# A change to a kernel

A Trainium2 kernel in Tile for eight cores. Each change is traced through the code before it is run; then its result is given, and at the end why.

## The reference

~~~python
import numpy as np
import jax
import jax.numpy as jnp
def _softmax(x, axis=-1):
    return jax.nn.softmax(x, axis=axis)
def _gelu(x):
    return jax.nn.gelu(x, approximate=True)
def _silu(x):
    return jax.nn.silu(x)
def _sigmoid(x):
    return jax.nn.sigmoid(x)
def _layernorm(x, axis=-1, eps=1e-05):
    m = jnp.mean(x, axis=axis, keepdims=True)
    v = jnp.var(x, axis=axis, keepdims=True)
    return (x - m) / jnp.sqrt(v + eps)
def _scatter_add(tgt, idx, src, axis=0):
    return tgt.at[idx].add(src)
def _segment_sum(src, seg, n):
    return jax.ops.segment_sum(src, seg, n)
kernel_name = 'mk_seq_preln_d1_jaxref_r8_1acb8f'
def setup_float32(seed: int=0):
    np.random.seed(seed)
    _w = jnp.asarray
    def _L0_attn_setup():
        import math
        import jax, jax.numpy as jnp
        import numpy as np
        NUM_HEADS = 32
        HIDDEN = 512
        HEAD_DIM = HIDDEN // NUM_HEADS
        NEG_INF = -1e+30
        def _alibi_slopes(n: int) -> jnp.ndarray:
            cp2 = 2 ** math.floor(math.log2(n))
            base = 2.0 ** (-2.0 ** (-(math.log2(cp2) - 3)))
            slopes = base ** np.arange(1, cp2 + 1, dtype=np.float64)
            if cp2 != n:
                extra_base = 2.0 ** (-2.0 ** (-(math.log2(2 * cp2) - 3)))
                rem = min(cp2, n - cp2)
                extra = extra_base ** np.arange(1, 1 + 2 * rem, 2, dtype=np.float64)
                slopes = np.concatenate([slopes, extra])
            return jnp.asarray(slopes, dtype=jnp.float32)
        key = jax.random.key(0)
        k1, k2, k3 = jax.random.split(key, 3)
        B, S = (2, 256)
        hidden_states = jax.random.normal(k1, (B, S, HIDDEN), dtype=jnp.float32)
        Wqkv = jax.random.normal(k2, (HIDDEN, NUM_HEADS * HEAD_DIM + 2 * HEAD_DIM), dtype=jnp.float32) * 0.02
        Wo = jax.random.normal(k3, (HIDDEN, HIDDEN), dtype=jnp.float32) * 0.02
        return {'hidden_states': hidden_states, 'Wqkv': Wqkv, 'Wo': Wo}
    _L0_attn_in = _L0_attn_setup()
    def _L0_ffn_setup():
        import jax, jax.numpy as jnp
        import numpy as np
        BATCH, TOK, DIM, OUT = (4, 256, 512, 512)
        E, R, TOP_K = (8, 16, 2)
        SCALING = 16.0 / R
        key = jax.random.key(0)
        ks = jax.random.split(key, 6)
        return {'x': jax.random.normal(ks[0], (BATCH, TOK, DIM), dtype=jnp.float32), 'W_base': jax.random.normal(ks[1], (OUT, DIM), dtype=jnp.float32) / np.sqrt(DIM), 'b_base': jax.random.normal(ks[2], (OUT,), dtype=jnp.float32) * 0.01, 'W_gate': jax.random.normal(ks[3], (E, DIM), dtype=jnp.float32) * 0.01, 'A': jax.random.normal(ks[4], (E, R, DIM), dtype=jnp.float32) / np.sqrt(DIM), 'B': jax.random.normal(ks[5], (OUT, OUT // OUT * R * 0 + R), dtype=jnp.float32)[None].repeat(E, 0) * 0.0 + jax.random.normal(ks[5], (E, OUT, R), dtype=jnp.float32) * 0.02}
    _L0_ffn_in = _L0_ffn_setup()
    _d = {'L0_attn_hidden_states': _L0_attn_in['hidden_states'], 'L0_attn_Wqkv': _L0_attn_in['Wqkv'], 'L0_attn_Wo': _L0_attn_in['Wo'], 'L0_ffn_W_base': _L0_ffn_in['W_base'], 'L0_ffn_b_base': _L0_ffn_in['b_base'], 'L0_ffn_W_gate': _L0_ffn_in['W_gate'], 'L0_ffn_A': _L0_ffn_in['A'], 'L0_ffn_B': _L0_ffn_in['B']}
    _x0 = _d['L0_attn_hidden_states']
    _d['L0_attn_hidden_states'] = jax.random.normal(jax.random.fold_in(jax.random.key(0), 1), (2, 1024, 512), dtype=_x0.dtype)
    del _x0
    return _d
def reference_float32(L0_attn_hidden_states, L0_attn_Wqkv, L0_attn_Wo, L0_ffn_W_base, L0_ffn_b_base, L0_ffn_W_gate, L0_ffn_A, L0_ffn_B):
    def _L0_attn_ref(hidden_states, Wqkv, Wo):
        import math
        import jax, jax.numpy as jnp
        import numpy as np
        NUM_HEADS = 32
        HIDDEN = 512
        HEAD_DIM = HIDDEN // NUM_HEADS
        NEG_INF = -1e+30
        def _alibi_slopes(n: int) -> jnp.ndarray:
            cp2 = 2 ** math.floor(math.log2(n))
            base = 2.0 ** (-2.0 ** (-(math.log2(cp2) - 3)))
            slopes = base ** np.arange(1, cp2 + 1, dtype=np.float64)
            if cp2 != n:
                extra_base = 2.0 ** (-2.0 ** (-(math.log2(2 * cp2) - 3)))
                rem = min(cp2, n - cp2)
                extra = extra_base ** np.arange(1, 1 + 2 * rem, 2, dtype=np.float64)
                slopes = np.concatenate([slopes, extra])
            return jnp.asarray(slopes, dtype=jnp.float32)
        B, S, H = hidden_states.shape
        nH, d = (NUM_HEADS, HEAD_DIM)
        scale = d ** (-0.5)
        qkv = hidden_states @ Wqkv
        q = qkv[..., :nH * d].reshape(B, S, nH, d)
        k = qkv[..., nH * d:nH * d + d]
        v = qkv[..., nH * d + d:]
        scores = jnp.einsum('bqhd,bkd->bhqk', q, k) * scale
        pos_q = jnp.arange(S)[:, None]
        pos_k = jnp.arange(S)[None, :]
        slopes = _alibi_slopes(nH)
        alibi = slopes[:, None, None] * (pos_k - pos_q).astype(jnp.float32)
        causal = pos_k <= pos_q
        scores = jnp.where(causal[None, None], scores + alibi[None], NEG_INF)
        probs = jax.nn.softmax(scores, axis=-1)
        attn = jnp.einsum('bhqk,bkd->bqhd', probs, v).reshape(B, S, H)
        return attn @ Wo
    def _L0_ffn_ref(x, W_base, b_base, W_gate, A, B):
        import jax, jax.numpy as jnp
        import numpy as np
        BATCH, TOK, DIM, OUT = (4, 256, 512, 512)
        E, R, TOP_K = (8, 16, 2)
        SCALING = 16.0 / R
        result = jnp.einsum('bnd,od->bno', x, W_base) + b_base
        logits = jnp.einsum('bnd,ed->bne', x, W_gate)
        probs = jax.nn.softmax(logits.astype(jnp.float32), axis=-1)
        top_p, top_i = jax.lax.top_k(probs, TOP_K)
        top_p = top_p / jnp.sum(top_p, axis=-1, keepdims=True)
        top_p = top_p.astype(x.dtype)
        route_w = jnp.sum(jax.nn.one_hot(top_i, E, dtype=x.dtype) * top_p[..., None], axis=-2)
        h = jnp.einsum('bnd,erd->bner', x, A)
        hw = h * route_w[..., None]
        delta = jnp.einsum('bner,eor->bno', hw, B)
        return result + delta * SCALING
    x = L0_attn_hidden_states
    x = x + _L0_attn_ref(_layernorm(x, axis=-1), L0_attn_Wqkv, L0_attn_Wo)
    x = x + _L0_ffn_ref(_layernorm(x, axis=-1), L0_ffn_W_base, L0_ffn_b_base, L0_ffn_W_gate, L0_ffn_A, L0_ffn_B)
    return x
_drawn_inputs = setup_float32
def setup_float32(seed=0):
    import zlib
    import numpy as np
    out = dict(_drawn_inputs(seed))
    spreads = {}
    factors = {'L0_ffn_b_base': 8.0}
    for name, (base, spread) in spreads.items():
        noise = np.random.default_rng([zlib.crc32(name.encode()), seed]).standard_normal(out[name].shape)
        drawn = base * np.exp(spread * noise) if base else spread * noise
        out[name] = jnp.asarray(drawn.astype(out[name].dtype))
    for name, factor in factors.items():
        out[name] = (out[name] * factor).astype(out[name].dtype)
    return out
def setup_inputs():
    return {k: jnp.asarray(v).astype(jnp.bfloat16) for k, v in setup_float32(0).items()}
def reference(**inputs):
    out = reference_float32(**{k: v.astype(jnp.float32) for k, v in inputs.items()})
    return jax.tree.map(lambda v: v.astype(jnp.bfloat16), out)
~~~

## The kernel

This version passes the check below.

~~~python
import numpy as np
import ml_dtypes
import concourse.bass as bass
import concourse.tile as tile
from concourse import mybir
BF = mybir.dt.bfloat16
F32 = mybir.dt.float32
U32 = mybir.dt.uint32
ACTF = mybir.ActivationFunctionType
OP = mybir.AluOpType
ENG = mybir.EngineType
AX = mybir.AxisListType
P = 128
NH, HD, D = 32, 16, 512
NKB = 8
def input_shard_spec():
    return {"L0_attn_hidden_states": ("core_a", None, None)}
def _tables():
    bf = ml_dtypes.bfloat16
    h = np.arange(1, NH + 1, dtype=np.float64)
    slopes = (2.0 ** (-h / 4.0)).astype(np.float32)
    s_hi = slopes.astype(bf).astype(np.float32)
    s_lo = (slopes - s_hi).astype(bf).astype(np.float32)
    aug = np.zeros((2, 16, P), np.float32)
    for t in range(4):
        for g in range(8):
            hh = 4 * g + t
            aug[1, g, 32 * t + 16] = s_hi[hh]
            aug[1, g, 32 * t + 17] = s_lo[hh]
            aug[1, g, 32 * t + 18] = s_hi[hh]
            aug[1, g, 32 * t + 19] = s_lo[hh]
            aug[0, g, 32 * t + 20] = -4.0 * slopes[hh]
        for b in range(8):
            aug[0, 8 + b, 32 * t + 16] = 1.0
            aug[0, 8 + b, 32 * t + 17] = 1.0
            aug[1, 8 + b, 32 * t + 18] = 128.0 * b
            aug[1, 8 + b, 32 * t + 19] = 128.0 * b
            aug[1, 8 + b, 32 * t + 20] = 1.0
    pos = np.zeros((2, 256), np.float32)
    pos[0] = np.arange(256)
    pos[1] = 1.0
    aug = np.concatenate([aug.reshape(2, 16 * P), pos], axis=1)
    m = np.zeros((4, P, 288), np.float32)
    for j in range(4):
        k = np.arange(P)[None, :]
        c = np.tile(np.arange(32), 4)[:, None]
        m[j, :, 0:128] = np.eye(P)
        m[j, :, 128:256] = np.where(4 * c + j >= k, 0.0, -1.0e30)
        m[j, :, 256:288] = np.tile(np.eye(32), (4, 1))
    return aug.astype(bf), m.astype(bf)
def kernel(tc, ins, outs):
    nc = tc.nc
    x = ins["L0_attn_hidden_states"]
    Wqkv = ins["L0_attn_Wqkv"]
    Wo = ins["L0_attn_Wo"]
    Wb = ins["L0_ffn_W_base"]
    bb = ins["L0_ffn_b_base"]
    Wg = ins["L0_ffn_W_gate"]
    A = ins["L0_ffn_A"]
    B = ins["L0_ffn_B"]
    out = outs[0]
    aug_np, m_np = _tables()
    aug_d = nc.inline_tensor(aug_np, name="tab_aug")
    m_d = nc.inline_tensor(m_np, name="tab_m")
    pid = nc.sync.partition_id()
    j = nc.sync.snap(pid % 4)
    with (
        tc.tile_pool(name="const", bufs=1) as cp,
        tc.tile_pool(name="work", bufs=3) as wp,
        tc.tile_pool(name="pt", bufs=6) as ptp,
        tc.tile_pool(name="ps_s", bufs=3, space=bass.MemoryType.PSUM) as pss,
        tc.tile_pool(name="ps_v", bufs=1, space=bass.MemoryType.PSUM) as psv,
        tc.tile_pool(name="ps_m", bufs=1, space=bass.MemoryType.PSUM) as psm,
    ):
        xq = [cp.tile([P, D], BF, name=f"xq{i}") for i in range(2)]
        xk = [cp.tile([P, D], BF, name=f"xk{i}") for i in range(NKB)]
        xv = x[0].rearrange("(i four) d -> i four d", four=4)
        tab = cp.tile([P, 288], BF, name="tab")
        aug = cp.tile([P, 18, P], BF, name="aug")
        wqkv = cp.tile([P, 4, 544], BF, name="wqkv")
        wo = cp.tile([P, 4, D], BF, name="wo")
        wb = cp.tile([P, 4, D], BF, name="wb")
        ag = cp.tile([P, D], BF, name="ag")
        wg = cp.tile([8, D], BF, name="wg")
        bt = cp.tile([P, 4, 8, 16], BF, name="bt")
        bias = cp.tile([P, D], BF, name="bias")
        wqp = cp.tile([P, 4, 32, 32], BF, name="wqp")
        wkp = cp.tile([P, 4, 4, 32], BF, name="wkp")
        VT = cp.tile([P, NKB, 32], BF, name="VT")
        nc.vector.memset(aug[:], 0.0)
        nc.sync.dma_start(out=xk[0][:], in_=x[0, 0:128, :])
        nc.scalar.dma_start(out=wqkv[:], in_=Wqkv[:, :].rearrange("(c p) n -> p c n", p=P))
        nc.sync.dma_start(out=xq[1][:], in_=xv[128:256, bass.ds(j, 1), :])
        nc.scalar.dma_start(out=aug[0:2].rearrange("p a b -> p (a b)"), in_=aug_d[:, :])
        nc.sync.dma_start(out=tab[:], in_=m_d[bass.ds(j, 1), :, :].rearrange("o p c -> p o c"))
        for kb in range(1, 8):
            nc.sync.dma_start(out=xk[kb][:], in_=x[0, kb * 128:(kb + 1) * 128, :])
        nc.sync.dma_start(out=xq[0][:], in_=xv[0:128, bass.ds(j, 1), :])
        nc.sync.dma_start(out=wb[:], in_=Wb[:, :].rearrange("(c p) n -> p c n", p=P))
        nc.sync.dma_start(out=ag[:], in_=A[:, :, :].rearrange("e r d -> (e r) d"))
        nc.sync.dma_start(out=wg[:], in_=Wg[:, :])
        nc.sync.dma_start(out=wo[:], in_=Wo[:, :].rearrange("(c p) n -> p c n", p=P))
        for oc in range(4):
            nc.sync.dma_start(out=bt[:, oc], in_=B[:, oc * 128:(oc + 1) * 128, :].rearrange("e p r -> p e r"))
        nc.sync.dma_start(out=bias[:], in_=bb[:].unsqueeze(0).broadcast_to((P, D)))
        ident, maskT, eye4 = tab[:, 0:128], tab[:, 128:256], tab[:, 256:288]
        pos = aug[:, 16:18].rearrange("p a b -> p (a b)")
        nc.vector.memset(wqp[:, :, 0:16, 16:32], 0.0)
        nc.vector.memset(wkp[:], 0.0)
        nc.vector.memset(VT[:], 0.0)
        nc.vector.memset(VT[:, :, 16:17], 1.0)
        neghalf = cp.tile([P, 1], F32, name="neghalf")
        nc.vector.memset(neghalf[:], -0.5)
        nc.gpsimd.memset(wqp[:, :, 16:32, 16:32], 0.0)
        iota8 = cp.tile([P, 8], F32, name="iota8")
        for e in range(8):
            nc.vector.memset(iota8[:, e:e + 1], float(e))
        wq3 = wqkv[:, :, 0:512].rearrange("p c (h d) -> p c h d", d=16)
        def ln_stats(src):
            st = wp.tile([P, 6], F32, tag="bnst", name="bnst")
            nc.vector.bn_stats(out=st[:], in_=src)
            mv = wp.tile([P, 2], F32, tag="bnmv", name="bnmv")
            nc.vector.bn_aggr(out=mv[:], in_=st[:])
            ve = wp.tile([P, 1], F32, tag="ve", name="ve")
            nc.gpsimd.tensor_scalar(out=ve[:], in0=mv[:, 1:2], scalar1=1e-5, scalar2=None, op0=OP.add)
            rs = wp.tile([P, 1], F32, tag="rs", name="rs")
            nc.gpsimd.tensor_tensor(out=rs[:], in0=ve[:], in1=neghalf[:], op=OP.pow)
            return mv, rs
        def layernorm(src, dst, eng):
            mv, rs = ln_stats(src)
            eng.tensor_scalar(out=dst, in0=src, scalar1=mv[:, 0:1], scalar2=rs[:], op0=OP.subtract, op1=OP.mult)
        KT = cp.tile([P, NKB, P], BF, name="KT")
        QT = cp.tile([P, 8, 256], BF, name="QT")
        xhk = [cp.tile([P, D], BF, name=f"xhk{i}") for i in range(NKB)]
        xhq = [cp.tile([P, D], BF, name=f"xhq{i}") for i in range(2)]
        xkT = {}
        xqT = [cp.tile([P, 4, P], BF, name=f"xqT{i}") for i in range(2)]
        def ps(pre, shape, dt):
            if pre:
                return pss.tile(shape, dt, tag="s", name="pm")
            return psm.tile(shape, dt, tag="m", name="pm")
        def transposed(src, dst, pre, eng=None):
            pt = ps(pre, [P, 4, P], BF)
            for c in range(4):
                nc.tensor.transpose(out=pt[:, c], in_=src[:, c * 128:(c + 1) * 128], identity=ident)
            if eng is None:
                nc.vector.tensor_copy(out=dst, in_=pt[:])
            else:
                eng.copy(out=dst, in_=pt[:])
        def kT(kb, pre=False):
            xkT[kb] = wp.tile([P, 4, P], BF, tag="xT", name="xT")
            transposed(xhk[kb], xkT[kb][:], pre)
        def kP(kb, pre=False):
            pk = ps(pre, [P, 160], F32)
            xT = xkT[kb]
            for c in range(4):
                nc.tensor.matmul(out=pk[:, 0:128], lhsT=wkp[:, c], rhs=xT[:, c], start=c == 0, stop=False, skip_group_check=True)
            nc.tensor.matmul(out=pk[:, 0:128], lhsT=aug[:, 8 + kb], rhs=pos[:, 0:128], start=False, stop=True, skip_group_check=True)
            for c in range(4):
                nc.tensor.matmul(out=pk[:, 128:144], lhsT=xT[:, c], rhs=wqkv[:, c, 528:544], start=c == 0, stop=c == 3, skip_group_check=True)
            nc.vector.tensor_copy(out=KT[:, kb], in_=pk[:, 0:128])
            nc.vector.tensor_copy(out=VT[:, kb, 0:16], in_=pk[:, 128:144])
        def qT(X, pre=False, eng=None):
            transposed(xhq[X], xqT[X][:], pre, eng)
        def qP(X, half, pre=False, eng=None):
            pq = ps(pre, [P, 4, P], F32)
            qs = slice(128 * X, 128 * X + 128)
            for gg in range(4):
                g = 4 * half + gg
                for c in range(4):
                    nc.tensor.matmul(out=pq[:, gg], lhsT=wqp[:, c, 4 * g:4 * g + 4], rhs=xqT[X][:, c], start=c == 0, stop=False, skip_group_check=True)
                nc.tensor.matmul(out=pq[:, gg], lhsT=aug[:, g], rhs=pos[:, qs], start=False, stop=True, skip_group_check=True)
            if eng is None:
                nc.vector.tensor_copy(out=QT[:, 4 * half:4 * half + 4, qs], in_=pq[:])
            else:
                eng.copy(out=QT[:, 4 * half:4 * half + 4, qs], in_=pq[:])
        PTd = {}
        for dk in range(1, 4):
            for n in range(2):
                PTd[dk, n] = cp.tile([P, 2, 4, P], BF, name=f"ptd{dk}_{n}")
        attn = [cp.tile([P, D], BF, name=f"attn{i}") for i in range(2)]
        def scores(X, half, kb):
            dk = kb - 4 * X
            off = 32 * dk if dk > 0 else 0
            w = 128 - off
            s = [pss.tile([P, 2, 512], F32, tag="s", name="s") for _ in range(2)]
            for t in range(4):
                nc.tensor.matmul(
                    out=s[t // 2][:, t % 2, 0:4 * w],
                    lhsT=KT[32 * t:32 * t + 32, kb],
                    rhs=QT[32 * t:32 * t + 32, 4 * half:4 * half + 4, 128 * X + off:128 * X + 128],
                    start=True, stop=dk < 0, skip_group_check=True)
            if dk >= 0:
                for t in range(4):
                    nc.tensor.matmul(
                        out=s[t // 2][:, t % 2, 0:4 * w].rearrange("p (g w) -> p g w", g=4)[:, :, 0:32],
                        lhsT=maskT[32 * t:32 * t + 32, :],
                        rhs=eye4[32 * t:32 * t + 32, :].unsqueeze(1).broadcast_to((32, 4, 32)),
                        start=False, stop=True, skip_group_check=True)
            pts = []
            for tp in range(2):
                if dk >= 1:
                    pt = PTd[dk, tp]
                else:
                    pt = ptp.tile([P, 2, 4, P], BF, tag="pt", name="pt")
                nc.scalar.activation(out=pt[:, :, :, off:], in_=s[tp][:, :, 0:4 * w].rearrange("p a (g w) -> p a g w", g=4), func=ACTF.Exp)
                pts.append(pt)
            return pts
        pvt = {}
        def pv(X, half, kb, pts, tp, first, last):
            if first and tp == 0:
                pvt[X, half] = psv.tile([P, 16, 32], F32, tag="pv", name="pv")
            acc = pvt[X, half]
            for tt in range(2):
                for gg in range(4):
                    nc.tensor.matmul(out=acc[:, 4 * gg + 2 * tp + tt], lhsT=pts[tp][:, tt, gg], rhs=VT[:, kb],
                                     start=first and tp == 0 and tt == 0 and gg == 0, stop=last, skip_group_check=True)
            if last and tp == 1:
                rc = wp.tile([P, 16, 1], F32, tag="rc", name="rc")
                nc.vector.reciprocal(out=rc[:], in_=acc[:, :, 16:17])
                nc.vector.tensor_tensor(out=attn[X][:, 256 * half:256 * half + 256].rearrange("p (h d) -> p h d", d=16),
                                        in0=acc[:, :, 0:16], in1=rc[:].broadcast_to((P, 16, 16)), op=OP.mult)
        wbT = cp.tile([P, 4, D], BF, name="wbT")
        agT = cp.tile([P, 4, 136], BF, name="agT")
        BT = cp.tile([P, D], BF, name="BT")
        wbc = cp.tile([P, 4, D], BF, name="wbc")
        agc = cp.tile([P, D], BF, name="agc")
        wgc = cp.tile([8, D], BF, name="wgc")
        def centre(src, dst, n):
            st = wp.tile([P, 6], F32, tag="bnst", name="bnst")
            nc.vector.bn_stats(out=st[0:n], in_=src)
            mv = wp.tile([P, 2], F32, tag="bnmv", name="bnmv")
            nc.vector.bn_aggr(out=mv[0:n], in_=st[0:n])
            nc.gpsimd.tensor_scalar(out=dst, in0=src, scalar1=mv[0:n, 0:1], scalar2=None, op0=OP.subtract)
        def wb_T(c):
            pt = ps(False, [P, 4, P], BF)
            for oc in range(4):
                nc.tensor.transpose(out=pt[:, oc], in_=wbc[:, oc, c * 128:(c + 1) * 128], identity=ident)
            nc.vector.tensor_copy(out=wbT[:, c], in_=pt[:].rearrange("p a b -> p (a b)"))
        def ag_T():
            pt = ps(False, [P, 4, 136], BF)
            for c in range(4):
                nc.tensor.transpose(out=pt[:, c, 0:128], in_=agc[:, c * 128:(c + 1) * 128], identity=ident)
            for c in range(4):
                nc.tensor.transpose(out=pt[:, c, 128:136], in_=wgc[:, c * 128:(c + 1) * 128], identity=ident[0:8, 0:8])
            nc.vector.tensor_copy(out=agT[:], in_=pt[:])
        def bt_T():
            pt = ps(False, [P, 4, P], BF)
            for oc in range(4):
                nc.tensor.transpose(out=pt[:, oc], in_=bt[:, oc].rearrange("p e r -> p (e r)"), identity=ident)
            nc.vector.tensor_copy(out=BT[:], in_=pt[:].rearrange("p a b -> p (a b)"))
        mine = [cp.tile([P, D], BF, name=f"mine{i}") for i in range(2)]
        def epilogue(X, pre):
            st = {}
            def e0():
                st["aT"] = wp.tile([P, 4, P], BF, tag="aT", name="aT")
                transposed(attn[X], st["aT"][:], pre)
            def e1():
                po = ps(pre, [P, D], F32)
                for c in range(4):
                    nc.tensor.matmul(out=po[:], lhsT=st["aT"][:, c], rhs=wo[:, c], start=c == 0, stop=c == 3)
                x1 = wp.tile([P, D], F32, tag="x1", name="x1")
                x1h = wp.tile([P, D], BF, tag="x1h", name="x1h")
                nc.vector.tensor_tensor(out=x1h[:], in0=po[:], in1=xq[X][:], op=OP.add)
                nc.vector.tensor_tensor(out=x1[:], in0=po[:], in1=xq[X][:], op=OP.add)
                st["x1h"], st["x1"] = x1h, x1
            def e2():
                st["yT"] = wp.tile([P, 4, P], BF, tag="yT", name="yT")
                transposed(st["x1h"], st["yT"][:], pre)
                st["mv"], st["rs"] = ln_stats(st["x1"][:])
                x1b = wp.tile([P, D], F32, tag="x1b", name="x1b")
                nc.gpsimd.tensor_tensor(out=x1b[:], in0=st["x1"][:], in1=bias[:], op=OP.add)
                st["x1b"] = x1b
            def e3():
                yT = st["yT"]
                ph = ps(pre, [P, 136], F32)
                for c in range(4):
                    nc.tensor.matmul(out=ph[:], lhsT=yT[:, c], rhs=agT[:, c], start=c == 0, stop=c == 3)
                hs = wp.tile([P, 136], F32, tag="hs", name="hs")
                nc.vector.tensor_copy(out=hs[:], in_=ph[:])
                lg = hs[:, 128:136]
                m8 = wp.tile([P, 8], F32, tag="m8", name="m8")
                nc.vector.max(out=m8[:], in_=lg)
                dd = wp.tile([P, 1], F32, tag="dd", name="dd")
                nc.vector.tensor_scalar(out=dd[:], in0=m8[:, 1:2], scalar1=m8[:, 0:1], scalar2=st["rs"][:], op0=OP.subtract, op1=OP.mult)
                ee = wp.tile([P, 1], F32, tag="ee", name="ee")
                nc.scalar.activation(out=ee[:], in_=dd[:], func=ACTF.Exp)
                ix = wp.tile([P, 8], U32, tag="ix", name="ix")
                nc.vector.max_index(out=ix[:], in_max=m8[:], in_values=lg)
                ixf = wp.tile([P, 2], F32, tag="ixf", name="ixf")
                nc.vector.tensor_copy(out=ixf[:], in_=ix[:, 0:2])
                o2 = wp.tile([P, 8], F32, tag="o2", name="o2")
                nc.vector.tensor_scalar(out=o2[:], in0=iota8[:], scalar1=ixf[:, 1:2], scalar2=ee[:], op0=OP.is_equal, op1=OP.mult)
                rw = wp.tile([P, 8, 1], F32, tag="rw", name="rw")
                nc.vector.scalar_tensor_tensor(out=rw[:], in0=iota8[:].unsqueeze(2), scalar=ixf[:, 0:1], in1=o2[:].unsqueeze(2), op0=OP.is_equal, op1=OP.add)
                e1 = wp.tile([P, 1], F32, tag="e1", name="e1")
                nc.vector.tensor_scalar(out=e1[:], in0=ee[:], scalar1=1.0, scalar2=None, op0=OP.add)
                w1 = wp.tile([P, 1], F32, tag="w1", name="w1")
                nc.vector.reciprocal(out=w1[:], in_=e1[:])
                hw = wp.tile([P, 128], BF, tag="hw", name="hw")
                nc.vector.scalar_tensor_tensor(out=hw[:].rearrange("p (e r) -> p e r", r=16), in0=hs[:, 0:128].rearrange("p (e r) -> p e r", r=16),
                                               scalar=w1[:], in1=rw[:].broadcast_to((P, 8, 16)), op0=OP.mult, op1=OP.mult)
                st["hw"] = hw
            def e4():
                pw = ps(pre, [P, P], BF)
                nc.tensor.transpose(out=pw[:], in_=st["hw"][:], identity=ident)
                st["hwT"] = wp.tile([P, P], BF, tag="hwT", name="hwT")
                nc.vector.tensor_copy(out=st["hwT"][:], in_=pw[:])
            def e5a():
                st["pf"] = ps(pre, [P, D], F32)
                for c in range(4):
                    nc.tensor.matmul(out=st["pf"][:], lhsT=st["yT"][:, c], rhs=wbT[:, c], start=c == 0, stop=False, skip_group_check=True)
            def e5b():
                nc.tensor.matmul(out=st["pf"][:], lhsT=st["hwT"][:], rhs=BT[:], start=False, stop=True, skip_group_check=True)
                nc.vector.scalar_tensor_tensor(out=mine[X][:], in0=st["pf"][:], scalar=st["rs"][:], in1=st["x1b"][:], op0=OP.mult, op1=OP.add)
            if pre:
                return [e0, e1, e2, e3, e5a, e4, e5b]
            return [e0, e1, e2, e3, e4, lambda: (e5a(), e5b())]
        every = [cp.tile([P, 8, D], BF, name=f"every{i}") for i in range(2)]
        def gather(X):
            with tc.collective(replica_groups=[list(range(8))], shared_outs=[every[X][:]], sems=1) as cc:
                (recv,) = cc.sems
                inc = cc.remote_dma_broadcast_einops(every[X][:], mine[X][:], remote_sem=recv, repeat="R p f -> S p R f")
                cc.wait_inc(recv, inc, acquire=[every[X][:]])
            ov = out[:, :, :].rearrange("b (X p j) d -> X p b j d", X=2, j=4)
            for b in range(2):
                nc.sync.dma_start(out=ov[X, :, b], in_=every[X][:, 4 * b:4 * b + 4, :])
        units = [(1, 0, kb) for kb in range(8)] + [(0, 0, kb) for kb in range(4)] + [(0, 1, kb) for kb in range(4)] + [(1, 1, kb) for kb in range(7, -1, -1)]
        N = len(units)
        firsts = {0, 8, 12, 16}
        lasts = {7, 11, 15, 23}
        ep0 = epilogue(0, False)
        L = lambda f, *a: (lambda: f(*a))
        m1 = {0: [L(kT, 2)], 1: [L(kT, 3)], 2: [L(kT, 4)], 3: [L(kT, 5)], 4: [L(kT, 6)], 5: [L(kT, 7)], 6: [L(qP, 0, 1)],
              8: [L(qP, 1, 1)], 9: [L(wb_T, 0)], 10: [L(wb_T, 1)], 12: [L(wb_T, 2)], 13: [L(wb_T, 3)], 14: [ag_T],
              17: [ep0[0]], 18: [ep0[1]], 19: [ep0[2]], 20: [ep0[3]], 21: [ep0[4]], 22: [ep0[5]]}
        m2 = {0: [L(kP, 2)], 1: [L(kP, 3)], 2: [L(kP, 4), L(qT, 0)], 3: [L(kP, 5)], 4: [L(kP, 6), L(qP, 0, 0)], 5: [L(kP, 7)],
              12: [bt_T], 22: [L(gather, 0)]}
        with tc.manual_schedule(engines={ENG.PE}):
            layernorm(xk[0][:], xhk[0][:], nc.vector)
            layernorm(xq[1][:], xhq[1][:], nc.vector)
            nc.vector.tensor_scalar(out=wkp[:, :, :, 0:16], in0=wqkv[:, :, 512:528].unsqueeze(2).broadcast_to((P, 4, 4, 16)), scalar1=0.25, scalar2=None, op0=OP.mult)
            nc.vector.tensor_copy(out=wqp[:, 0:2, 0:16, 0:16], in_=wq3[:, 0:2, 0:16])
            nc.scalar.copy(out=wqp[:, 2:4, 0:16, 0:16], in_=wq3[:, 2:4, 0:16])
            qT(1, True)
            kT(0, True)
            layernorm(xk[1][:], xhk[1][:], nc.gpsimd)
            qP(1, 0, True, nc.scalar)
            kP(0, True)
            kT(1, False)
            for kb in range(2, 4):
                layernorm(xk[kb][:], xhk[kb][:], nc.gpsimd)
            pts = {0: scores(*units[0])}
            kP(1, False)
            layernorm(xk[4][:], xhk[4][:], nc.gpsimd)
            layernorm(xq[0][:], xhq[0][:], nc.gpsimd)
            for kb in range(5, 8):
                layernorm(xk[kb][:], xhk[kb][:], nc.gpsimd)
            for c in range(4):
                nc.gpsimd.tensor_copy(out=wqp[:, c, 16:32, 0:16], in_=wq3[:, c, 16:32])
            for dk in range(1, 4):
                for n in range(2):
                    nc.gpsimd.memset(PTd[dk, n][:, :, :, 0:32 * dk], 0.0)
            for oc in range(4):
                centre(wb[:, oc], wbc[:, oc], P)
            centre(ag[:], agc[:], P)
            centre(wg[:], wgc[:], 8)
            pend = []
            for n in range(N):
                u = units[n]
                if n + 1 < N:
                    pts[n + 1] = scores(*units[n + 1])
                for f in m1.get(n, []):
                    f()
                for a in pend:
                    pv(*a)
                pend = []
                a = (*u, pts[n], 0, n in firsts, n in lasts)
                b = (*u, pts[n], 1, n in firsts, n in lasts)
                if n in firsts and n > 0:
                    pend = [a, b]
                else:
                    pv(*a)
                    pend = [b]
                for f in m2.get(n, []):
                    f()
            for a in pend:
                pv(*a)
            for f in epilogue(1, True):
                f()
        gather(1)
~~~

## The check

Each version is built for the chip and then run in the instruction-level simulator with its race detector on. The run must end, and the outputs must be finite and agree with the reference within bounds. A version can fail by a data race, a semaphore race, a deadlock, NaN or inf, wrong values, a read of memory that it has not written, or a refusal by the build. The simulator fills memory that was never written with NaN and refuses most reads of bytes that still belong to an earlier tile. Tile gives a tile its slot at its first write; tiles of one tag take their slots in the order in which the code first writes them, while other ready work may be reordered; a deadlock over slots is found when the kernel is built.

## Change 1, to the kernel above

~~~diff
--- before.py
+++ after.py
@@ -39,7 +39,9 @@
     pos = np.zeros((2, 256), np.float32)
     pos[0] = np.arange(256)
     pos[1] = 1.0
-    aug = np.concatenate([aug.reshape(2, 16 * P), pos], axis=1)
+    augA = np.concatenate([aug[:, 0:4].reshape(2, 4 * P), aug[:, 8].reshape(2, P), pos], axis=1)
+    augB = np.concatenate([aug[:, 4:8].reshape(2, 4 * P), aug[:, 9:16].reshape(2, 7 * P)], axis=1)
+    aug = np.concatenate([augA, augB], axis=1)
     m = np.zeros((4, P, 288), np.float32)
     for j in range(4):
         k = np.arange(P)[None, :]
@@ -76,7 +78,8 @@
         xk = [cp.tile([P, D], BF, name=f"xk{i}") for i in range(NKB)]
         xv = x[0].rearrange("(i four) d -> i four d", four=4)
         tab = cp.tile([P, 288], BF, name="tab")
-        aug = cp.tile([P, 18, P], BF, name="aug")
+        augA = cp.tile([P, 7, P], BF, name="augA")
+        augB = cp.tile([P, 11, P], BF, name="augB")
         wqkv = cp.tile([P, 4, 544], BF, name="wqkv")
         wo = cp.tile([P, 4, D], BF, name="wo")
         wb = cp.tile([P, 4, D], BF, name="wb")
@@ -87,48 +90,67 @@
         wqp = cp.tile([P, 4, 32, 32], BF, name="wqp")
         wkp = cp.tile([P, 4, 4, 32], BF, name="wkp")
         VT = cp.tile([P, NKB, 32], BF, name="VT")
-        nc.vector.memset(aug[:], 0.0)
+        zero = cp.tile([P, 512], BF, name="zero")
+        nc.vector.memset(zero[:], 0.0)
+        nc.vector.memset(augA[:], 0.0)
         nc.sync.dma_start(out=xk[0][:], in_=x[0, 0:128, :])
-        nc.scalar.dma_start(out=wqkv[:], in_=Wqkv[:, :].rearrange("(c p) n -> p c n", p=P))
+        wqv = Wqkv[:, :].rearrange("(c p) n -> p c n", p=P)
+        nc.scalar.dma_start(out=wqkv[:, :, 512:544], in_=wqv[:, :, 512:544])
         nc.sync.dma_start(out=xq[1][:], in_=xv[128:256, bass.ds(j, 1), :])
-        nc.scalar.dma_start(out=aug[0:2].rearrange("p a b -> p (a b)"), in_=aug_d[:, :])
+        nc.scalar.dma_start(out=wqkv[:, :, 0:256], in_=wqv[:, :, 0:256])
         nc.sync.dma_start(out=tab[:], in_=m_d[bass.ds(j, 1), :, :].rearrange("o p c -> p o c"))
-        for kb in range(1, 8):
+        nc.scalar.dma_start(out=augA[0:2].rearrange("p a b -> p (a b)"), in_=aug_d[:, 0:7 * P])
+        nc.sync.dma_start(out=xk[1][:], in_=x[0, 128:256, :])
+        nc.sync.dma_start(out=xk[2][:], in_=x[0, 256:384, :])
+        nc.sync.dma_start(out=wqkv[:, :, 256:512], in_=wqv[:, :, 256:512])
+        for kb in range(3, 8):
             nc.sync.dma_start(out=xk[kb][:], in_=x[0, kb * 128:(kb + 1) * 128, :])
+        nc.sync.dma_start(out=augB[0:2].rearrange("p a b -> p (a b)"), in_=aug_d[:, 7 * P:18 * P])
         nc.sync.dma_start(out=xq[0][:], in_=xv[0:128, bass.ds(j, 1), :])
         nc.sync.dma_start(out=wb[:], in_=Wb[:, :].rearrange("(c p) n -> p c n", p=P))
         nc.sync.dma_start(out=ag[:], in_=A[:, :, :].rearrange("e r d -> (e r) d"))
         nc.sync.dma_start(out=wg[:], in_=Wg[:, :])
-        nc.sync.dma_start(out=wo[:], in_=Wo[:, :].rearrange("(c p) n -> p c n", p=P))
         for oc in range(4):
             nc.sync.dma_start(out=bt[:, oc], in_=B[:, oc * 128:(oc + 1) * 128, :].rearrange("e p r -> p e r"))
+        nc.sync.dma_start(out=wo[:], in_=Wo[:, :].rearrange("(c p) n -> p c n", p=P))
         nc.sync.dma_start(out=bias[:], in_=bb[:].unsqueeze(0).broadcast_to((P, D)))
         ident, maskT, eye4 = tab[:, 0:128], tab[:, 128:256], tab[:, 256:288]
-        pos = aug[:, 16:18].rearrange("p a b -> p (a b)")
+        pos = augA[:, 5:7].rearrange("p a b -> p (a b)")
+        def augq(g):
+            return augA[:, g] if g < 4 else augB[:, g - 4]
+        def augk(kb):
+            return augA[:, 4] if kb == 0 else augB[:, 3 + kb]
         nc.vector.memset(wqp[:, :, 0:16, 16:32], 0.0)
         nc.vector.memset(wkp[:], 0.0)
         nc.vector.memset(VT[:], 0.0)
         nc.vector.memset(VT[:, :, 16:17], 1.0)
         neghalf = cp.tile([P, 1], F32, name="neghalf")
         nc.vector.memset(neghalf[:], -0.5)
-        nc.gpsimd.memset(wqp[:, :, 16:32, 16:32], 0.0)
         iota8 = cp.tile([P, 8], F32, name="iota8")
         for e in range(8):
             nc.vector.memset(iota8[:, e:e + 1], float(e))
         wq3 = wqkv[:, :, 0:512].rearrange("p c (h d) -> p c h d", d=16)
-        def ln_stats(src):
-            st = wp.tile([P, 6], F32, tag="bnst", name="bnst")
+        stats = {}
+        def ln_stats(key, src):
+            st = cp.tile([P, 6], F32, name=f"bnst{key}")
             nc.vector.bn_stats(out=st[:], in_=src)
-            mv = wp.tile([P, 2], F32, tag="bnmv", name="bnmv")
+            mv = cp.tile([P, 2], F32, name=f"bnmv{key}")
             nc.vector.bn_aggr(out=mv[:], in_=st[:])
-            ve = wp.tile([P, 1], F32, tag="ve", name="ve")
-            nc.gpsimd.tensor_scalar(out=ve[:], in0=mv[:, 1:2], scalar1=1e-5, scalar2=None, op0=OP.add)
-            rs = wp.tile([P, 1], F32, tag="rs", name="rs")
-            nc.gpsimd.tensor_tensor(out=rs[:], in0=ve[:], in1=neghalf[:], op=OP.pow)
-            return mv, rs
-        def layernorm(src, dst, eng):
-            mv, rs = ln_stats(src)
-            eng.tensor_scalar(out=dst, in0=src, scalar1=mv[:, 0:1], scalar2=rs[:], op0=OP.subtract, op1=OP.mult)
+            rs = cp.tile([P, 1], F32, name=f"rs{key}")
+            nc.gpsimd.tensor_scalar(out=rs[:], in0=mv[:, 1:2], scalar1=1e-5, scalar2=None, op0=OP.add)
+            nc.gpsimd.tensor_tensor(out=rs[:], in0=rs[:], in1=neghalf[:], op=OP.pow)
+            stats[key] = (mv, rs)
+        def ln_apply(key, src, dst):
+            mv, rs = stats[key]
+            nc.vector.tensor_scalar(out=dst, in0=src, scalar1=mv[:, 0:1], scalar2=rs[:], op0=OP.subtract, op1=OP.mult)
+        def k_stat(kb):
+            ln_stats(f"k{kb}", xk[kb][:])
+        def k_norm(kb):
+            ln_apply(f"k{kb}", xk[kb][:], xhk[kb][:])
+        def q_stat(X):
+            ln_stats(f"q{X}", xq[X][:])
+        def q_norm(X):
+            ln_apply(f"q{X}", xq[X][:], xhq[X][:])
         KT = cp.tile([P, NKB, P], BF, name="KT")
         QT = cp.tile([P, 8, 256], BF, name="QT")
         xhk = [cp.tile([P, D], BF, name=f"xhk{i}") for i in range(NKB)]
@@ -155,7 +177,7 @@
             xT = xkT[kb]
             for c in range(4):
                 nc.tensor.matmul(out=pk[:, 0:128], lhsT=wkp[:, c], rhs=xT[:, c], start=c == 0, stop=False, skip_group_check=True)
-            nc.tensor.matmul(out=pk[:, 0:128], lhsT=aug[:, 8 + kb], rhs=pos[:, 0:128], start=False, stop=True, skip_group_check=True)
+            nc.tensor.matmul(out=pk[:, 0:128], lhsT=augk(kb), rhs=pos[:, 0:128], start=False, stop=True, skip_group_check=True)
             for c in range(4):
                 nc.tensor.matmul(out=pk[:, 128:144], lhsT=xT[:, c], rhs=wqkv[:, c, 528:544], start=c == 0, stop=c == 3, skip_group_check=True)
             nc.vector.tensor_copy(out=KT[:, kb], in_=pk[:, 0:128])
@@ -169,7 +191,7 @@
                 g = 4 * half + gg
                 for c in range(4):
                     nc.tensor.matmul(out=pq[:, gg], lhsT=wqp[:, c, 4 * g:4 * g + 4], rhs=xqT[X][:, c], start=c == 0, stop=False, skip_group_check=True)
-                nc.tensor.matmul(out=pq[:, gg], lhsT=aug[:, g], rhs=pos[:, qs], start=False, stop=True, skip_group_check=True)
+                nc.tensor.matmul(out=pq[:, gg], lhsT=augq(g), rhs=pos[:, qs], start=False, stop=True, skip_group_check=True)
             if eng is None:
                 nc.vector.tensor_copy(out=QT[:, 4 * half:4 * half + 4, qs], in_=pq[:])
             else:
@@ -231,7 +253,7 @@
             nc.vector.bn_stats(out=st[0:n], in_=src)
             mv = wp.tile([P, 2], F32, tag="bnmv", name="bnmv")
             nc.vector.bn_aggr(out=mv[0:n], in_=st[0:n])
-            nc.gpsimd.tensor_scalar(out=dst, in0=src, scalar1=mv[0:n, 0:1], scalar2=None, op0=OP.subtract)
+            nc.vector.tensor_scalar(out=dst, in0=src, scalar1=mv[0:n, 0:1], scalar2=None, op0=OP.subtract)
         def wb_T(c):
             pt = ps(False, [P, 4, P], BF)
             for oc in range(4):
@@ -252,70 +274,82 @@
         mine = [cp.tile([P, D], BF, name=f"mine{i}") for i in range(2)]
         def epilogue(X, pre):
             st = {}
-            def e0():
-                st["aT"] = wp.tile([P, 4, P], BF, tag="aT", name="aT")
-                transposed(attn[X], st["aT"][:], pre)
-            def e1():
-                po = ps(pre, [P, D], F32)
-                for c in range(4):
-                    nc.tensor.matmul(out=po[:], lhsT=st["aT"][:, c], rhs=wo[:, c], start=c == 0, stop=c == 3)
-                x1 = wp.tile([P, D], F32, tag="x1", name="x1")
-                x1h = wp.tile([P, D], BF, tag="x1h", name="x1h")
-                nc.vector.tensor_tensor(out=x1h[:], in0=po[:], in1=xq[X][:], op=OP.add)
-                nc.vector.tensor_tensor(out=x1[:], in0=po[:], in1=xq[X][:], op=OP.add)
-                st["x1h"], st["x1"] = x1h, x1
+            def t_half(h):
+                if "aT" not in st:
+                    st["aT"] = cp.tile([P, 4, P], BF, name=f"aT{X}")
+                pt = ps(pre and h == 1, [P, 2, P], BF)
+                for c in range(2):
+                    nc.tensor.transpose(out=pt[:, c], in_=attn[X][:, (2 * h + c) * 128:(2 * h + c + 1) * 128], identity=ident)
+                nc.vector.tensor_copy(out=st["aT"][:, 2 * h:2 * h + 2], in_=pt[:])
+            def e1a():
+                st["po"] = ps(pre, [P, D], F32)
+                nc.tensor.matmul(out=st["po"][:], lhsT=ident, rhs=xq[X][:], start=True, stop=False, skip_group_check=True)
+                for c in range(2):
+                    nc.tensor.matmul(out=st["po"][:], lhsT=st["aT"][:, c], rhs=wo[:, c], start=False, stop=False, skip_group_check=True)
+            def e1b():
+                po = st["po"]
+                for c in range(2, 4):
+                    nc.tensor.matmul(out=po[:], lhsT=st["aT"][:, c], rhs=wo[:, c], start=False, stop=c == 3, skip_group_check=True)
+                x1h = cp.tile([P, D], BF, name=f"x1h{X}")
+                if pre:
+                    nc.scalar.copy(out=x1h[:], in_=po[:])
+                else:
+                    nc.vector.tensor_copy(out=x1h[:], in_=po[:])
+                ln_stats(f"f{X}", po[:])
+                st["rs"] = stats[f"f{X}"][1]
+                st["x1h"] = x1h
+                x1b = cp.tile([P, D], F32, name=f"x1b{X}")
+                st["x1b"] = x1b
+                if not pre:
+                    nc.vector.tensor_tensor(out=x1b[:], in0=po[:], in1=bias[:], op=OP.add)
             def e2():
-                st["yT"] = wp.tile([P, 4, P], BF, tag="yT", name="yT")
+                st["yT"] = cp.tile([P, 4, P], BF, name=f"yT{X}")
                 transposed(st["x1h"], st["yT"][:], pre)
-                st["mv"], st["rs"] = ln_stats(st["x1"][:])
-                x1b = wp.tile([P, D], F32, tag="x1b", name="x1b")
-                nc.gpsimd.tensor_tensor(out=x1b[:], in0=st["x1"][:], in1=bias[:], op=OP.add)
-                st["x1b"] = x1b
             def e3():
                 yT = st["yT"]
                 ph = ps(pre, [P, 136], F32)
                 for c in range(4):
                     nc.tensor.matmul(out=ph[:], lhsT=yT[:, c], rhs=agT[:, c], start=c == 0, stop=c == 3)
-                hs = wp.tile([P, 136], F32, tag="hs", name="hs")
+                hs = cp.tile([P, 136], F32, name=f"hs{X}")
                 nc.vector.tensor_copy(out=hs[:], in_=ph[:])
                 lg = hs[:, 128:136]
-                m8 = wp.tile([P, 8], F32, tag="m8", name="m8")
+                m8 = cp.tile([P, 8], F32, name=f"m8{X}")
                 nc.vector.max(out=m8[:], in_=lg)
-                dd = wp.tile([P, 1], F32, tag="dd", name="dd")
+                dd = cp.tile([P, 1], F32, name=f"dd{X}")
                 nc.vector.tensor_scalar(out=dd[:], in0=m8[:, 1:2], scalar1=m8[:, 0:1], scalar2=st["rs"][:], op0=OP.subtract, op1=OP.mult)
-                ee = wp.tile([P, 1], F32, tag="ee", name="ee")
+                ee = cp.tile([P, 1], F32, name=f"ee{X}")
                 nc.scalar.activation(out=ee[:], in_=dd[:], func=ACTF.Exp)
-                ix = wp.tile([P, 8], U32, tag="ix", name="ix")
+                ix = cp.tile([P, 8], U32, name=f"ix{X}")
                 nc.vector.max_index(out=ix[:], in_max=m8[:], in_values=lg)
-                ixf = wp.tile([P, 2], F32, tag="ixf", name="ixf")
+                ixf = cp.tile([P, 2], F32, name=f"ixf{X}")
                 nc.vector.tensor_copy(out=ixf[:], in_=ix[:, 0:2])
-                o2 = wp.tile([P, 8], F32, tag="o2", name="o2")
+                if pre:
+                    nc.vector.tensor_tensor(out=st["x1b"][:], in0=st["po"][:], in1=bias[:], op=OP.add)
+                o2 = cp.tile([P, 8], F32, name=f"o2{X}")
                 nc.vector.tensor_scalar(out=o2[:], in0=iota8[:], scalar1=ixf[:, 1:2], scalar2=ee[:], op0=OP.is_equal, op1=OP.mult)
-                rw = wp.tile([P, 8, 1], F32, tag="rw", name="rw")
+                e1 = cp.tile([P, 1], F32, name=f"e1{X}")
+                nc.vector.tensor_scalar(out=e1[:], in0=ee[:], scalar1=1.0, scalar2=None, op0=OP.add)
+                rw = cp.tile([P, 8, 1], F32, name=f"rw{X}")
                 nc.vector.scalar_tensor_tensor(out=rw[:], in0=iota8[:].unsqueeze(2), scalar=ixf[:, 0:1], in1=o2[:].unsqueeze(2), op0=OP.is_equal, op1=OP.add)
-                e1 = wp.tile([P, 1], F32, tag="e1", name="e1")
-                nc.vector.tensor_scalar(out=e1[:], in0=ee[:], scalar1=1.0, scalar2=None, op0=OP.add)
-                w1 = wp.tile([P, 1], F32, tag="w1", name="w1")
+                w1 = cp.tile([P, 1], F32, name=f"w1{X}")
                 nc.vector.reciprocal(out=w1[:], in_=e1[:])
-                hw = wp.tile([P, 128], BF, tag="hw", name="hw")
+                hw = cp.tile([P, 128], BF, name=f"hw{X}")
                 nc.vector.scalar_tensor_tensor(out=hw[:].rearrange("p (e r) -> p e r", r=16), in0=hs[:, 0:128].rearrange("p (e r) -> p e r", r=16),
                                                scalar=w1[:], in1=rw[:].broadcast_to((P, 8, 16)), op0=OP.mult, op1=OP.mult)
                 st["hw"] = hw
             def e4():
                 pw = ps(pre, [P, P], BF)
                 nc.tensor.transpose(out=pw[:], in_=st["hw"][:], identity=ident)
-                st["hwT"] = wp.tile([P, P], BF, tag="hwT", name="hwT")
+                st["hwT"] = cp.tile([P, P], BF, name=f"hwT{X}")
                 nc.vector.tensor_copy(out=st["hwT"][:], in_=pw[:])
             def e5a():
-                st["pf"] = ps(pre, [P, D], F32)
+                st["pf"] = psm.tile([P, D], F32, tag="m", name="pm")
                 for c in range(4):
                     nc.tensor.matmul(out=st["pf"][:], lhsT=st["yT"][:, c], rhs=wbT[:, c], start=c == 0, stop=False, skip_group_check=True)
             def e5b():
                 nc.tensor.matmul(out=st["pf"][:], lhsT=st["hwT"][:], rhs=BT[:], start=False, stop=True, skip_group_check=True)
                 nc.vector.scalar_tensor_tensor(out=mine[X][:], in0=st["pf"][:], scalar=st["rs"][:], in1=st["x1b"][:], op0=OP.mult, op1=OP.add)
-            if pre:
-                return [e0, e1, e2, e3, e5a, e4, e5b]
-            return [e0, e1, e2, e3, e4, lambda: (e5a(), e5b())]
+            return dict(t_half=t_half, e1a=e1a, e1b=e1b, e2=e2, e3=e3, e4=e4, e5a=e5a, e5b=e5b)
         every = [cp.tile([P, 8, D], BF, name=f"every{i}") for i in range(2)]
         def gather(X):
             with tc.collective(replica_groups=[list(range(8))], shared_outs=[every[X][:]], sems=1) as cc:
@@ -325,46 +359,53 @@
             ov = out[:, :, :].rearrange("b (X p j) d -> X p b j d", X=2, j=4)
             for b in range(2):
                 nc.sync.dma_start(out=ov[X, :, b], in_=every[X][:, 4 * b:4 * b + 4, :])
-        units = [(1, 0, kb) for kb in range(8)] + [(0, 0, kb) for kb in range(4)] + [(0, 1, kb) for kb in range(4)] + [(1, 1, kb) for kb in range(7, -1, -1)]
+        units = ([(1, 0, kb) for kb in range(8)] + [(1, 1, kb) for kb in (0, 7, 1, 6, 2, 5, 3, 4)]
+                 + [(0, 0, kb) for kb in (0, 3, 1, 2)] + [(0, 1, kb) for kb in (0, 3, 1, 2)])
         N = len(units)
-        firsts = {0, 8, 12, 16}
-        lasts = {7, 11, 15, 23}
-        ep0 = epilogue(0, False)
-        L = lambda f, *a: (lambda: f(*a))
-        m1 = {0: [L(kT, 2)], 1: [L(kT, 3)], 2: [L(kT, 4)], 3: [L(kT, 5)], 4: [L(kT, 6)], 5: [L(kT, 7)], 6: [L(qP, 0, 1)],
-              8: [L(qP, 1, 1)], 9: [L(wb_T, 0)], 10: [L(wb_T, 1)], 12: [L(wb_T, 2)], 13: [L(wb_T, 3)], 14: [ag_T],
-              17: [ep0[0]], 18: [ep0[1]], 19: [ep0[2]], 20: [ep0[3]], 21: [ep0[4]], 22: [ep0[5]]}
-        m2 = {0: [L(kP, 2)], 1: [L(kP, 3)], 2: [L(kP, 4), L(qT, 0)], 3: [L(kP, 5)], 4: [L(kP, 6), L(qP, 0, 0)], 5: [L(kP, 7)],
-              12: [bt_T], 22: [L(gather, 0)]}
-        with tc.manual_schedule(engines={ENG.PE}):
-            layernorm(xk[0][:], xhk[0][:], nc.vector)
-            layernorm(xq[1][:], xhq[1][:], nc.vector)
+        firsts = {0, 8, 16, 20}
+        lasts = {7, 15, 19, 23}
+        ep1 = epilogue(1, False)
+        ep0 = epilogue(0, True)
+        def L(f, *a):
+            return lambda: f(*a)
+        def cw(oc):
+            return lambda: centre(wb[:, oc], wbc[:, oc], P)
+        m1 = {0: [L(k_stat, 3), L(kT, 2)], 1: [L(k_stat, 4), L(kT, 3)], 2: [L(k_stat, 5), L(kT, 4)], 3: [L(k_stat, 6), L(kT, 5)],
+              4: [L(k_stat, 7), L(kT, 6)], 5: [L(q_stat, 0), L(kT, 7)], 6: [L(qP, 1, 1)],
+              8: [cw(0), L(qT, 0)], 10: [cw(2), L(qP, 0, 0)], 12: [L(qP, 0, 1)], 13: [L(wb_T, 0)], 14: [L(wb_T, 1)], 15: [L(wb_T, 3)],
+              16: [L(ep1["t_half"], 0)], 17: [L(ep1["t_half"], 1)], 18: [ep1["e1a"], ep1["e1b"]], 19: [ep1["e2"]], 20: [ep1["e3"]], 21: [], 22: [ep1["e4"]], 23: [ep1["e5a"], ep1["e5b"]]}
+        m2 = {0: [L(k_norm, 3), L(kP, 2)], 1: [L(k_norm, 4), L(kP, 3)], 2: [L(k_norm, 5), L(kP, 4)], 3: [L(k_norm, 6), L(kP, 5)], 4: [L(k_norm, 7), L(kP, 6)],
+              5: [L(q_norm, 0), L(kP, 7)], 8: [cw(1)], 10: [cw(3)], 12: [lambda: centre(ag[:], agc[:], P)], 13: [lambda: centre(wg[:], wgc[:], 8)],
+              14: [L(wb_T, 2)], 15: [ag_T], 16: [bt_T], 22: [], 23: [L(ep0["t_half"], 0)]}
+        with tc.manual_schedule(engines={ENG.PE, ENG.DVE, ENG.Activation, ENG.Pool}):
+            warm = pss.tile([P, 512], F32, tag="s", name="warm")
+            for i in range(10):
+                nc.tensor.matmul(out=warm[:], lhsT=zero[:, 0:128], rhs=zero[:], start=True, stop=True, skip_group_check=True)
+            nc.gpsimd.memset(augB[:], 0.0)
+            k_stat(0)
+            q_stat(1)
             nc.vector.tensor_scalar(out=wkp[:, :, :, 0:16], in0=wqkv[:, :, 512:528].unsqueeze(2).broadcast_to((P, 4, 4, 16)), scalar1=0.25, scalar2=None, op0=OP.mult)
+            k_norm(0)
+            kT(0, True)
             nc.vector.tensor_copy(out=wqp[:, 0:2, 0:16, 0:16], in_=wq3[:, 0:2, 0:16])
             nc.scalar.copy(out=wqp[:, 2:4, 0:16, 0:16], in_=wq3[:, 2:4, 0:16])
-            qT(1, True)
-            kT(0, True)
-            layernorm(xk[1][:], xhk[1][:], nc.gpsimd)
+            q_norm(1)
+            qT(1, True, nc.scalar)
+            k_stat(1)
+            kP(0, True)
             qP(1, 0, True, nc.scalar)
-            kP(0, True)
-            kT(1, False)
-            for kb in range(2, 4):
-                layernorm(xk[kb][:], xhk[kb][:], nc.gpsimd)
+            k_norm(1)
+            kT(1, True)
+            k_stat(2)
             pts = {0: scores(*units[0])}
             kP(1, False)
-            layernorm(xk[4][:], xhk[4][:], nc.gpsimd)
-            layernorm(xq[0][:], xhq[0][:], nc.gpsimd)
-            for kb in range(5, 8):
-                layernorm(xk[kb][:], xhk[kb][:], nc.gpsimd)
+            k_norm(2)
+            nc.gpsimd.memset(wqp[:, :, 16:32, 16:32], 0.0)
             for c in range(4):
                 nc.gpsimd.tensor_copy(out=wqp[:, c, 16:32, 0:16], in_=wq3[:, c, 16:32])
             for dk in range(1, 4):
                 for n in range(2):
                     nc.gpsimd.memset(PTd[dk, n][:, :, :, 0:32 * dk], 0.0)
-            for oc in range(4):
-                centre(wb[:, oc], wbc[:, oc], P)
-            centre(ag[:], agc[:], P)
-            centre(wg[:], wgc[:], 8)
             pend = []
             for n in range(N):
                 u = units[n]
@@ -386,6 +427,13 @@
                     f()
             for a in pend:
                 pv(*a)
-            for f in epilogue(1, True):
-                f()
+            ep0["e1a"]()
+            ep0["t_half"](1)
+            ep0["e1b"]()
+            ep0["e2"]()
+            ep0["e5a"]()
+            ep0["e3"]()
+            ep0["e4"]()
+            ep0["e5b"]()
         gather(1)
+        gather(0)
~~~

### Trace

1. Hunks, in order.
- `_tables`: the 18 table blocks are repacked as `augA` (q groups 0-3, k block 0, pos) and `augB` (q groups 4-7, k blocks 1-7).
- Tiles: `aug` becomes `augA` [P,7,P] and `augB` [P,11,P]; `zero` is new.
- Loads: `wqkv` comes in three column pieces, the tables in two, `wo` later. The memset of the whole `aug` becomes one of `augA` here. The Pool memset of `wqp` moves down.
- Statistics go to per-key const tiles, with `stats`, `k_stat`, `k_norm`, `q_stat`, `q_norm`.
- `kP`/`qP` read `augk`/`augq`; `centre` moves to DVE.
- Epilogue is split; the residual goes in through an identity matmul; x1b reads PSUM; `e5a` always uses tag "m".
- `units` reordered, hooks moved, four engines hand-ordered, a `warm` tile, a Pool memset of `augB`, `gather(0)` after `gather(1)`.

2. Table packing. Is the indexing right? `augA` holds g 0-3 at 0-3, block 8 at 4, pos at 5-6: `augk(0)` gives 4 and `pos` is `augA[:, 5:7]`. `augB` holds g 4-7 at 0-3 and blocks 9-15 at 4-10: `augk(1)` gives 3+1=4, `augk(7)` gives 10. Widths are 7·128 and 11·128, matching `aug_d[:, 0:7 * P]` and `[:, 7 * P:18 * P]`. The indices agree.

3. Who writes the two tables, and in what order? For `augA`: `nc.vector.memset(augA[:], 0.0)`, then the scalar-queue DMA into `augA[0:2]`. Zero first, data second.
For `augB`: `nc.sync.dma_start(out=augB[0:2]...)` stands in the load section. The only memset, `nc.gpsimd.memset(augB[:], 0.0)`, stands inside the later `manual_schedule` block and covers all 128 partitions, rows 0 and 1 included. Tile tracks WAW by the order of the trace, so the memset waits for the DMA and then zeroes what it brought. No later line loads `augB` again, so every `kP(kb)` with kb ≥ 1 and every `qP` with half 1 reads zeros.

4. What do zeros do? `kP(1)`: `augk(1)` contributes 0, so KT rows 32t+16..20 of blocks 1-7 are 0 in place of k, k, 128b, 128b, 1. `qP(·,1)`: QT rows 16..20 for groups 4-7 are 0. The score then lacks `slope*(k-4i)` for heads 16-31 everywhere, and for heads 0-15 in every key block but 0. Head 0 (slope 0.84) should attend to a few near keys; at position 600 it instead spreads nearly evenly over keys 128..600. The mask is a separate matmul from `maskT` and still holds. Scores stay small or negative, so exp is finite, and each row keeps unmasked terms, so the denominator is positive. Neither NaN nor inf follows.
Size: v has standard deviation near 0.45. With the bias the attention output is about 0.13 on average over heads, and after `Wo` about 0.06 against x of about 1. Nearly all of that becomes wrong, a few per cent of the output in norm and several tenths at the worst elements, far beyond bf16 rounding. The values are finite and wrong.

5. Is there a second order fault in the PTd reuse? Unit 7 is (1,0,7), dk=3; unit 9 is (1,1,7), dk=3. At n=7, `pend=[b]` keeps unit 7's tp=1. At n=8, `scores(*units[9])` runs first and its Exp writes `PTd[3,1]`; only afterwards does `pv(*a)` for unit 7 tp=1 read `PTd[3,1]`. By trace order that read takes unit 9's probabilities, of other heads. It is ordered by dependencies, so not a race, but it is again wrong for queries from 896 up in half 0. The earlier list had the pair 15/16, (0,1,3) and (1,1,7), whose heads, mask and relative bias are identical, so only the small q·k part differed there. Here the slopes differ.

6. Deadlock over slots? Each dependence points backward in the emitted order, so only a tile held past a later allocation can close a cycle. Tag "s" has 3 slots. In the tail, `po` takes one and is held until the x1b add in `e3`; `t_half(1)` and `e2` take the others, and their copies are emitted before `ph`. `ph` needs one slot while `po` stays held, and the add follows the `hs` copy on DVE. A strictly rotating choice would give `ph` the slot of `po` and a cycle; Tile's slots come from a free pool, and `t_half(1)`'s is free. Tag "m": in ep1, `po` is read last in `e1b`, before `e2`; `pf` is finished before ep0's `t_half(0)`; ep0's `pf` is then alone. No cycle is found.

7. Could the early Pool memset stall for ever? It waits for a DMA on the sync queue, and the loads ahead of that DMA wait on no compute inside the block. It only delays.

8. Remaining producers. `scores` of unit 8 at n=7 needs `qP(1,1)`, done at m1[6]. Unit 16 at n=15 needs `qP(0,0)`, at 10; unit 20 at n=19 needs `qP(0,1)`, at 12. `k_norm(3)` in m2[0] precedes `kT(3)` in m1[1]. `wb_T(0)` at 13 follows `cw(3)` in m2[10]. `ag_T` in m2[15] follows centres at 12 and 13. attn[1]'s second half is written at n=16 by the pending pv, before `t_half(1)` at 17. All are written in time.

9. Operand rules. `bn_stats` on `po` and the x1b add each have one PSUM input, which the Trainium skill's PSUM page allows for VectorE; no Pool instruction takes PSUM. `po` is 512 fp32, one bank, with `start=True` only on the identity matmul, so later matmuls accumulate. `warm` is fully written and never read. Banks are 6+1+1=8. Const tiles replace triple-buffered work tiles, so SBUF does not grow notably.

10. Weighing. The zeroed `augB` is certain on every schedule and removes most of the position bias; the PTd overwrite is a smaller certain error of the same kind. No earlier refusal, race or hang was established. The residual doubt is a loose bound or the slot choice in step 6. The forecast is finite outputs that disagree with the reference.

Verdict before the run: it gives wrong values (chance of passing: 5 in 100).

### Result

The version gave wrong values.

~~~text
AssertionError: relative error 5.077146e-02 > 2e-2
assert 0.050771464562742875 < 0.02
~~~

## Trying a fix

Step 3's late `nc.gpsimd.memset(augB[:], 0.0)` explains most of relative error 5.077146e-02 against 2e-2, as step 4 sized it. It must precede the `augB` load. Step 5's overwrite of `PTd[3, 1]` is to be mended too: in this emitted order, units using one `PTd` tile should stand three or more places apart.

~~~diff
--- before.py
+++ after.py
@@ -94,4 +94,5 @@
         nc.vector.memset(zero[:], 0.0)
         nc.vector.memset(augA[:], 0.0)
+        nc.gpsimd.memset(augB[:], 0.0)
         nc.sync.dma_start(out=xk[0][:], in_=x[0, 0:128, :])
         wqv = Wqkv[:, :].rearrange("(c p) n -> p c n", p=P)
@@ -360,5 +361,5 @@
             for b in range(2):
                 nc.sync.dma_start(out=ov[X, :, b], in_=every[X][:, 4 * b:4 * b + 4, :])
-        units = ([(1, 0, kb) for kb in range(8)] + [(1, 1, kb) for kb in (0, 7, 1, 6, 2, 5, 3, 4)]
+        units = ([(1, 0, kb) for kb in range(8)] + [(1, 1, kb) for kb in (0, 6, 1, 7, 2, 5, 3, 4)]
                  + [(0, 0, kb) for kb in (0, 3, 1, 2)] + [(0, 1, kb) for kb in (0, 3, 1, 2)])
         N = len(units)
@@ -382,5 +383,4 @@
             for i in range(10):
                 nc.tensor.matmul(out=warm[:], lhsT=zero[:, 0:128], rhs=zero[:], start=True, stop=True, skip_group_check=True)
-            nc.gpsimd.memset(augB[:], 0.0)
             k_stat(0)
             q_stat(1)
~~~

With the memset traced first, the load keeps rows 0 and 1. After the swap dk=2 serves units 6 and 9, and dk=3 units 7 and 11; for dk 1 to 3 every other same-dk gap is at least three, so each pending `pv` reads its own probabilities. Tile sizes and slot counts stay as built. The risk left is a smaller numerical fault hidden by the zeroed table, which the reading of the epilogue did not find. Chance of passing: 92 in 100.

The patched version passed the check.

The pass confirms that the two edits together cure the failure; the patched version was not run on a chip. No run tested the unit swap alone, so "explains most of" is an estimate. The patch cures both faults. It gives up the late fill: the `augB` load, and the loads queued behind it, now wait for Pool. The first passing kernel has the same kind of overwrite between units 15 and 16, a further place to mend.

## Why change 1 failed

Two overlapping writes to one tile land in the order in which the code writes them, so the later one stays. This comes from Tile's dependency tracking. Before the change, `nc.vector.memset(aug[:], 0.0)` stood ahead of the table load. A `PTd` tile is reused in code order too: a new `Exp` written ahead of a pending `pv` replaces what that `pv` reads.

The erased table follows from ordered writes, not from a checker rule, so a chip would compute the same wrong scores (not run).

The trace in hindsight. Step 3 decided it, and step 4's estimate has the size of the error that was measured.

Step 5's "Here the slopes differ" is true of the heads but has no effect on these scores: in the failing version neither unit 7 nor unit 9 has any position bias in key block 7, because `augk(7)` is zero, so only their q·k parts differ. With the table restored and the failing version's order of units, the biases would differ too.

The overwrite of `PTd[3, 1]` is real by the emitted order. The patched version removes it by moving unit (1, 1, 7) from place 9 to place 11.

Step 6 left the slot choice open; the build produced a program that ran to the comparison, so no slot deadlock arose.

To carry over. When a table tile is split and its zero fill is moved, check for each new tile that the fill still stands ahead of the load in the code, since a later full-tile memset is ordered behind the DMA and erases it without any race report. When units that share a fixed tile are reordered, check that the last pending read of each use still stands ahead of the next write.
